# A change to a kernel

A Trainium2 kernel in raw Bass. Each change is traced through the code before it is run; then its result is given, and at the end why.

## The inputs

From the reference program:

~~~python
kernel_name = 'mk_adaln_d2_jaxref_r8_079e14'
~~~

The reference program's inputs, by name, type and shape:

~~~text
L0_attn_x: float32 [16, 512, 128]
L0_attn_A: float32 [128, 16, 16]
L0_attn_Bp: float32 [128, 16]
L0_attn_Cp: float32 [128, 16]
L0_attn_Dp: float32 [128]
L0_attn_Wg: float32 [128, 128]
L0_attn_bg: float32 [128]
L0_attn_gamma: float32 [128]
L0_attn_beta: float32 [128]
L0_ffn_gate_w: float32 [128, 8]
L0_ffn_gate_b: float32 [8]
L0_ffn_expert_w: float32 [8, 128, 128]
L0_ffn_expert_b: float32 [8, 128]
L0_c: float32 [16, 128]
L0_wmod: float32 [128, 768]
L1_attn_Wq: float32 [128, 128]
L1_attn_bq: float32 [128]
L1_attn_Wk: float32 [128, 128]
L1_attn_bk: float32 [128]
L1_attn_Wv: float32 [128, 128]
L1_attn_bv: float32 [128]
L1_attn_Wo: float32 [128, 128]
L1_attn_bo: float32 [128]
L1_ffn_norm_scale: float32 [128]
L1_ffn_gate_w: float32 [128, 8]
L1_ffn_gate_b: float32 [8]
L1_ffn_mlp1_w: float32 [8, 128, 512]
L1_ffn_mlp1_b: float32 [8, 512]
L1_ffn_mlp2_w: float32 [8, 256, 128]
L1_ffn_mlp2_b: float32 [8, 128]
L1_c: float32 [16, 128]
L1_wmod: float32 [128, 768]
~~~

## The kernel

This version passes the check below. Parts that the changes do not touch are left out, as marked.

~~~python
from contextlib import ExitStack
import concourse.bass as bass
from concourse import mybir
from concourse.alu_op_type import AluOpType as ALU
F32 = mybir.dt.float32
BF16 = mybir.dt.bfloat16
I32 = mybir.dt.int32
U32 = mybir.dt.uint32
ACT = mybir.ActivationFunctionType
AX = mybir.AxisListType
P = 128
D = 128
C = 4
N = 16
R = 8
# ... lines 16 to 18 left out
E = 8
I2 = 512
# ... lines 21 to 29 left out
def build(nc, a, out):
    B = a["x"].shape[0]
    NI = B // U
    TILES = B * C
# ... lines 34 to 37 left out
    with ctx:
        def sb(name, shape, dt=F32, scope=ctx):
            names_used.append(name)
            return scope.enter_context(nc.sbuf_tensor(f"{name}_{len(names_used)}", shape, dt))
        phase_sems = []
        passed = nc.alloc_semaphore(name="passed")
        def sem(name):
            phase_sems.append(nc.alloc_semaphore(name=name))
            return phase_sems[-1]
# ... lines 47 to 49 left out
        def wait(eng, semaphore, value):
            eng.wait_ge(semaphore, value)
# ... lines 52 to 56 left out
        ps = ctx.enter_context(nc.psum_tensor("ps", [P, 8, 512], F32))
# ... lines 58 to 65 left out
        xg = sb("xg", [P, D, TILES])
# ... lines 67 to 74 left out
        with ExitStack() as sc:
# ... lines 76 to 79 left out
            GQ = G // FOURS
# ... lines 81 to 161 left out
            with nc.Block() as block:
# ... lines 163 to 213 left out
                def _(dve):
# ... lines 215 to 287 left out
                    for lv in range(LEVELS):
                        m = 1 << lv
                        for q in range(FOURS):
# ... lines 291 to 293 left out
                            gs = slice(GQ * q, GQ * (q + 1))
# ... lines 295 to 337 left out
                def _(act):
# ... lines 339 to 342 left out
                    def modulation():
                        act.wait_ge(s_modT, 1)
                        for j in range(8):
                            last = nc.scalar.activation(mod_t[:, j, :], ps[:, 6, 16 * j:16 * j + B], ACT.Copy,
                                                        bias=float(j in (CA0, CB0, CA1)))
# ... lines 348 to 366 left out
                    for lv in range(LEVELS):
# ... lines 368 to 370 left out
                        for q in range(FOURS):
                            slot = FOURS * lv + q
                            gs = slice(GQ * q, GQ * (q + 1))
# ... lines 374 to 382 left out
                    def modulated(b):
# ... lines 384 to 386 left out
                        nc.scalar.activation(h_t[b % U][:, :], ps[:, TURN + b % 2, :], ACT.Identity,
                                             bias=mod_t[:, SA0, b:b + 1], scale=mod_t[:, CA0, b:b + 1]).then_inc(s_h, 1)
# ... lines 389 to 403 left out
                def _(pe):
# ... lines 405 to 459 left out
                    def final(n):
                        bank = FIN + n % 2
# ... lines 462 to 496 left out
        with ExitStack() as sc:
# ... lines 498 to 529 left out
                def exists(self, v):
                    return not isinstance(self.i, int) or 0 <= self.i * U + v < G
                def done(self, name, v):
                    if self.exists(v):
                        self.eng.wait_ge(s2[name], self.value(U, v + 1))
# ... lines 535 to 541 left out
            with nc.Block() as block:
# ... lines 543 to 553 left out
                def _(act):
                    def body(g, steps):
                        for v in steps:
                            if g.exists(v - 4):
                                g.done("out_ps", v - 4)
                                nc.scalar.activation(g.channels(v - 4), ps[:, 4 + v % U, 0:R * TS].rearrange("p (r t) -> p r t", r=R), ACT.Copy).then_inc(s_yc, 1)
# ... lines 560 to 637 left out
        with ExitStack() as sc:
# ... lines 639 to 646 left out
            which = sb("which", [K3, 2], scope=sc)
# ... lines 648 to 683 left out
            def exists(w):
                return 0 <= w < B
            def done(eng, name, w):
                if exists(w):
                    eng.wait_ge(s[name], w + 1)
# ... lines 689 to 691 left out
            def expert(eng, name, w, e):
                w, e = w + e // E, e % E
                if exists(w):
                    eng.wait_ge(s[name], w * E + e + 1)
            with nc.Block() as block:
                @block.sync
                def _(sp):
# ... lines 699 to 703 left out
                    sp.dma_start(gw0[:, :], a["gw0"]).then_inc(s["weights"], 16)
                    sp.dma_start(gb0[:, 0, :], a["gb0"].partition_broadcast(P)).then_inc(s["weights"], 16)
                    for j in range(3):
                        sp.dma_start(ebf[j * E:(j + 1) * E, :], a["eb0"]).then_inc(s["weights"], 16)
                    sp.dma_start(ew0[:, :, :], a["ew0"]).then_inc(s["weights"], 16)
# ... lines 709 to 785 left out
                def _(act):
# ... lines 787 to 795 left out
                    def norm_y(w):
                        if exists(w):
                            done(act, "y_shift", w)
                            done(act, "joined", w - 2)
                            for c in range(C):
                                t = w * C + c
                                last = nc.scalar.activation(yn[w % 2][:, c, :], features_of(t), ACT.Identity, bias=shift_y[:, t:t + 1],
                                                            scale=rs_y[:, t:t + 1])
                            last.then_inc(s["y_normed"], 1)
                    def norm_x(w):
                        if exists(w):
                            done(act, "x_shift", w)
                            done(act, "turned", w - 2)
                            for c in range(C):
                                t = w * C + c
                                last = nc.scalar.activation(xn[w % 2][:, c, :], x_tok[:, t, :], ACT.Identity, bias=shift_x[:, t:t + 1],
                                                            scale=rs_x[:, t:t + 1])
                            last.then_inc(s["normed"], 1)
                    def feat(w):
                        if exists(w):
                            done(act, "turned", w)
                            expert(act, "masked", w - W, E - 1)
                            nc.scalar.activation(f_t[w % W][:, :], ps[:, TURN, :], ACT.Identity, bias=mod_t[:, SB0, w:w + 1],
                                                 scale=mod_t[:, CB0, w:w + 1]).then_inc(s["feat"], 1)
                    def hot_half(w):
                        if exists(w):
                            done(act, "hot_ps", w)
                            landed(act, s_kept, w - W)
                            nc.scalar.activation(hot_b[w % W][:, :], ps[0:K3, HOT, :], ACT.Copy).then_inc(s["hot_b"], 1)
                    def scaled(w):
                        if exists(w):
                            expert(act, "product", w, E - 1)
                            done(act, "moe_ps", w - 2)
                            nc.scalar.activation(moe_t[w % 2][:, :], ps[:, w % 2, :], ACT.Copy, scale=mod_t[:, GB0, w:w + 1]).then_inc(s["moe_t"], 1)
# ... lines 830 to 850 left out
                def _(dve):
# ... lines 852 to 878 left out
                    def best(w):
                        if exists(w):
                            done(dve, "lg_ps", w)
                            nc.vector.tensor_tensor(logit[:, :, :], ps[:, LOGIT, 0:C * E].rearrange("p (t e) -> p t e", e=E),
                                                    gb0[:, :, :].to_broadcast([P, C, E]), ALU.add).then_inc(s["lg"], 1)
# ... lines 884 to 904 left out
                    def bias_pieces():
                        dve.wait_ge(s["weights"], 6 * 16)
# ... lines 907 to 953 left out
                def _(pe):
# ... lines 955 to 982 left out
                    def bias(w):
# ... lines 984 to 992 left out
                    pe.wait_ge(s["weights"], 6 * 16)
# ... lines 994 to 1004 left out
                    product(6, 6); product(6, 7); bias(7); product(7, 0); turn(10); product(7, 1); logits(9); product(7, 2); product(7, 3)
                    turn_back(6); product(7, 4); product(7, 5); turn_hot(9); product(7, 6); product(7, 7); bias(8); product(8, 0)
                    turn(11); product(8, 1); logits(10); product(8, 2); product(8, 3); turn_back(7); product(8, 4); product(8, 5)
                    turn_hot(10); product(8, 6); product(8, 7); bias(9); product(9, 0); turn(12); product(9, 1); logits(11); product(9, 2)
                    product(9, 3); turn_back(8); product(9, 4); product(9, 5); turn_hot(11); product(9, 6); product(9, 7); bias(10)
                    product(10, 0); turn(13); product(10, 1); logits(12); product(10, 2); product(10, 3); turn_back(9); product(10, 4)
                    product(10, 5); turn_hot(12); product(10, 6); product(10, 7); bias(11); product(11, 0); turn(14); product(11, 1)
                    logits(13); product(11, 2); product(11, 3); turn_back(10); product(11, 4); product(11, 5); turn_hot(13)
                    product(11, 6); product(11, 7); bias(12); logits(14); product(12, 0); product(12, 1); product(12, 2); turn(15)
                    turn_back(11); product(12, 3); turn_hot(14); logits(15); product(12, 4); product(12, 5); product(12, 6)
                    product(12, 7); bias(13); turn_hot(15); product(13, 0); product(13, 1); product(13, 2); product(13, 3); product(13, 4)
                    product(13, 5); product(13, 6); turn_back(12); product(13, 7); bias(14); product(14, 0); product(14, 1)
                    product(14, 2); product(14, 3); product(14, 4); product(14, 5); product(14, 6); product(14, 7); bias(15)
# ... lines 1018 to 1020 left out
        QK = 2 * D
        VE = HD + 1
        PAY = D + 4
        S = 2
        SP = S * P
        CAP = B * C * P + SP
# ... lines 1027 to 1035 stand in the diff
        NP = BT // V
        parts = nc.dram_tensor("parts", [(2 * TILES + S * BT) * P, D], F32).ap()
        number = sb("number", [P, BT])
        cnt = sb("cnt", [P, E])
        cnti = sb("cnti", [P, E], I32)
        nti = sb("nti", [P, E], I32)
        ntile = sb("ntile", [P, E])
        upto = sb("upto_e", [P, E])
        first = sb("first", [P, E])
        step = sb("step", [P, E])
        last_tile = sb("last_tile", [P, 1])
        surplus = sb("surplus", [P, BT])
        beside = sb("beside", [P, BT, S])
        expert = sb("expert", [P, BT])
        row = sb("row", [P, BT])
        meta = sb("meta", [P, BT], I32)
        digits = sb("digits", [P, NP, V])
        packf = sb("packf", [P, NP])
        packs = sb("packs", [P, NP], I32)
        base = sb("base", [P, E])
        far = sb("far", [P, S, PAY])
        with ExitStack() as sc:
# ... lines 1058 to 1064 left out
            ns = sb("ns", [P, 1], scope=sc)
# ... lines 1066 to 1073 left out
            which = sb("which", [3, 2], scope=sc)
# ... lines 1075 to 1087 left out
            qk = [sb(f"qk{j}", [P, 2, C * P], scope=sc) for j in range(2)]
            ex = sb("ex", [P, 2, C * P], scope=sc)
            lg = sb("lg", [P, 2, C * P], scope=sc)
# ... lines 1091 to 1113 left out
            place = sb("place", [P, C], scope=sc)
# ... lines 1115 to 1118 left out
            slot0 = sb("slot0", [P, E], scope=sc)
            rank = sb("rank", [P, C, E], scope=sc)
            sel = sb("sel", [P, 2, C, E], scope=sc)
            pos = sb("pos", [P, 2, C], scope=sc)
            posu = [sb(f"posu{j}", [P, 2, C], U32, scope=sc) for j in range(2)]
            names = ("first", "weights", "slots", "heads", "split", "init", "nrm0", "turned", "feat", "k_ps", "q_ps", "v_ps", "v", "abs_k", "abs_q", "relu_k", "relu_q",
# ... lines 1125 to 1131 stand in the diff
            counts = sb("counts", [P, E], I32, scope=sc)
            ge, gst = (q[:, :, :].rearrange("p e t -> p (e t)")[:, 0:BT * E].rearrange("p (b e) -> p b e", e=E) for q in qc)
            SCATTERS = 2 * C
            NUM = 4
            Q_PS, K_PS, V_PS = 5, 6, 7
            DEN, X_TURN, STATE = 5, 5, 5
            WO, SPREAD, PAY_TURN, RANK = 6, 6, 6, 6
            BACK, K1, LOGIT = 7, 7, 7
            GROUPS = P // (2 * H)
# ... lines 1141 to 1152 stand in the diff
            act_t = [f_t[v][:, :].rearrange("p (f t) -> p f t", f=2) for v in range(2)]
            yw = [(h4 + gx)[v // 2][:, S * (v % 2):S * (v % 2 + 1), :] for v in range(V)]
            own = sb("own", [P, 4, V, S], scope=sc)
            dest = sb("dest", [P, V, S], U32, scope=sc)
            Q = 8
            flat = [q[:, :, :].rearrange("p a b -> p (a b)") for q in qk + [ex, lg, qc[0]]] + [kvb[:, q * HD * D:(q + 1) * HD * D] for q in range(KB)]
            part = [q.rearrange("p (c j d) -> p c j d", c=C, j=2) for q in flat]
            gates = payb[:, 0:B * D].rearrange("p (b d) -> p b d", d=D)
            s_part = [sem(f"p5_part{q}") for q in range(Q)]
            s_gate = sem("p5_gates")
            s_sum = sem("p5_sum")
# ... lines 1164 to 1170 stand in the diff
            s_out = [sem(f"p4_out{v}") for v in range(V)]
            class Tiles:
                def __init__(self, eng, i):
                    self.eng, self.i, self.made = eng, i, {}
                def value(self, per, k):
                    if isinstance(self.i, int):
# ... lines 1177 to 1180 left out
                def exists(self, v):
                    return not isinstance(self.i, int) or 0 <= self.i * V + v < BT
                def done(self, name, v, alone=False):
                    if self.exists(v):
                        (hold if alone else wait)(self.eng, m[name], self.value(V, v + 1))
                def landed(self, sems, v, per=1):
                    if self.exists(v):
                        wait(self.eng, sems[v % V], self.value(16 * per, 16 * per * (v // V) + 16 * per))
                def grouped(self, name, v, per=1, k=1, alone=False):
                    if self.exists(v):
                        (hold if alone else wait)(self.eng, m[name], self.value(per * V // GT, per * (v // GT) + k))
# ... lines 1192 to 1195 left out
                def packed(self, ahead=0):
                    i = self.i + ahead
                    at = slice(i, i + 1) if isinstance(i, int) else bass.ds(i, 1)
                    return self.eng.value_load(packs[0:1, at], min_val=0, max_val=E ** V - 1)
                def expert(self, packed, v):
                    return self.eng.snap((packed >> (3 * v)) & (E - 1), min_val=0, max_val=E - 1)
# ... lines 1202 to 1206 left out
            def need(eng, name, count):
                if count > seen.get((eng, name), 0):
                    eng.wait_ge(s[name], count)
                    seen[eng, name] = count
            def exists(w):
                return 0 <= w < B
# ... lines 1213 to 1222 left out
            with nc.Block() as block:
                @block.sync
                def _(sp):
                    sp.dma_start(bkf[:, :], a["bqkv"][D:QK].partition_broadcast(3)).then_inc(s["first"], 16)
                    sp.dma_start(wqkv[:, :], a["Wqkv_t"]).then_inc(s["first"], 16)
                    sp.dma_start(b2f, a["b2"].rearrange("e d -> (e d)").partition_broadcast(3)).then_inc(m["bias"], 16)
                    with nc.allow_non_contiguous_dma(reason="one number per partition"):
                        sp.dma_start(bq[:, :], a["bqkv"][0:D].rearrange("(p o) -> p o", o=1)).then_inc(s["first"], 16)
# ... lines 1231 to 1233 left out
                        sp.dma_start(ns[:, :], a["ns"].rearrange("(p o) -> p o", o=1)).then_inc(s["weights"], 16)
                    wo_by_slot = a["Wo_t"].rearrange("(h e) d -> h e d", e=HD)
                    for e in range(HD):
                        sp.dma_start(wo[e * H:(e + 1) * H, :], wo_by_slot[:, e, :]).then_inc(s["slots"], 16)
                    sp.wait_ge(s["heads"], 1)
                    sp.dma_start(gw[:, 0:E], a["gw1"]).then_inc(s["weights"], 16)
                    sp.dma_start(gb[:, 0, :], a["gb1"].partition_broadcast(P)).then_inc(s["weights"], 16)
                    def load(w):
                        sp.dma_start(rows[w % W][:, :, :], rows_dram[w:w + 1, 2 * D:5 * D].rearrange("o (j d) -> (o j) d", d=D).partition_broadcast(P)).then_inc(
# ... lines 1243 to 1253 stand in the diff
                        need(sp, "gx", w - W + 1)
                        load(w)
                    for u in range(W):
                        sp.wait_ge(s_rows[u], 16 * (B // W))
                    sp.wait_ge(s["place"], 1)
                    for e in range(E // 2):
# ... lines 1260 to 1283 stand in the diff
                    for b in range(B):
                        if b >= Q:
                            sp.wait_ge(s_total, b - Q + 1)
                        sp.dma_start(part[b % Q][:, :, :, :].rearrange("p c j d -> p (c j d)"), both[:, b, :]).then_inc(s_part[b % Q], 16)
                    for q in range(Q):
# ... lines 1289 to 1347 left out
                def _(act):
# ... lines 1349 to 1351 left out
                    def variance_log(w):
                        if exists(w):
# ... lines 1354 to 1357 left out
                            nc.scalar.activation(rv[w % 2][:, :], mv[w % 2][:, :, 1], ACT.Ln, bias=eps[:, :]).then_inc(s["lv"], 1)
                    def variance_root(w):
                        if exists(w):
                            need(act, "lv", w + 1)
                            nc.scalar.activation(rv[w % 2][:, :], rv[w % 2][:, :], ACT.Exp, scale=-0.5).then_inc(s["rs"], 1)
                    def square_log(w):
                        if exists(w):
                            need(act, "sq", w + 1)
                            need(act, "pay", w - 1)
                            nc.scalar.activation(rm[w % 2][:, :], ms[w % 2][:, :], ACT.Ln, bias=eps[:, :], scale=1.0 / D).then_inc(s["me"], 1)
                    def square_root(w):
                        if exists(w):
                            need(act, "me", w + 1)
                            nc.scalar.activation(rm[w % 2][:, :], rm[w % 2][:, :], ACT.Exp, scale=-0.5).then_inc(s["rm"], 1)
                    def payload(w):
                        if exists(w):
# ... lines 1374 to 1378 left out
                            nc.scalar.activation(pay[w % PB][:, :, D:D + 1], place[:, :].unsqueeze(2), ACT.Copy, bias=float(2 * C * P * w)).then_inc(s["pay"], 1)
# ... lines 1380 to 1385 left out
                    def abs_queries(w):
                        if exists(w):
                            if w == 0:
                                act.wait_ge(s["first"], 3 * 16)
                            need(act, "q_ps", w + 1)
                            need(act, "sub", w)
                            nc.scalar.activation(ex[:, 0, :], ps[:, Q_PS, :], ACT.Abs, bias=bq[:, :]).then_inc(s["abs_q"], 1)
                    def abs_keys(w):
                        if exists(w):
                            need(act, "k_ps", w + 1)
                            need(act, "sub", w)
                            nc.scalar.activation(ex[:, 1, :], ps[:, K_PS, :], ACT.Abs).then_inc(s["abs_k"], 1)
                    def relu_queries(w):
                        if exists(w):
                            if w == 0:
                                act.wait_ge(s["first"], 3 * 16)
# ... lines 1402 to 1404 left out
                            nc.scalar.activation(qk[w % 2][:, 0, :], ps[:, Q_PS, :], ACT.Relu, bias=bq[:, :]).then_inc(s["relu_q"], 1)
                    def relu_keys(w):
                        if exists(w):
# ... lines 1408 to 1411 left out
                            nc.scalar.activation(qk[w % 2][:, 1, :], ps[:, K_PS, :], ACT.Relu).then_inc(s["relu_k"], 1)
                    def values(w):
                        if exists(w):
# ... lines 1415 to 1417 left out
                            nc.scalar.activation(v1[w % 2][:, :, 0:HD, :].rearrange("p c e h -> p c h e"),
                                                 ps[:, V_PS, :].rearrange("p (c h e) -> p c h e", c=C, h=H), ACT.Copy).then_inc(s["v"], 1)
                    def exponentials(w):
                        if exists(w):
                            need(act, "abs_k", w + 1)
                            need(act, "abs_q", w + 1)
                            nc.scalar.activation(ex[:, :, :], ex[:, :, :], ACT.Exp, scale=-1.0).then_inc(s["exp"], 1)
                    def ones_added(w):
                        if exists(w):
                            need(act, "exp", w + 1)
                            need(act, "qk", w)
                            nc.scalar.activation(lg[:, :, :], ex[:, :, :], ACT.Copy, bias=1.0).then_inc(s["u1"], 1)
                    def spread(w):
                        if exists(w):
                            need(act, "spread_ps", w + 1)
                            need(act, "att", w)
                            nc.scalar.activation(rb[:, :], ps[:, SPREAD, :], ACT.Copy).then_inc(s["spread"], 1)
                    def projected(w):
                        if exists(w):
# ... lines 1437 to 1439 left out
                            nc.scalar.activation(wom[:, :], ps[:, WO, :], ACT.Identity, bias=mod_t[:, GA_BO, w:w + 1],
                                                 scale=mod_t[:, GA1, w:w + 1]).then_inc(s["wo_t"], 1)
                    def weigh(w):
                        if exists(w):
# ... lines 1444 to 1448 left out
                            nc.scalar.activation(pay[w % PB][:, :, D + 1:D + 2], idf[:, 1, :].unsqueeze(2), ACT.Copy).then_inc(s["labels"], 1)
                            need(act, "ee", w + 1)
                            nc.scalar.activation(wts[:, 2, :], wts[:, 1, :], ACT.Copy, bias=1.0).then_inc(s["e1"], 1)
                    def logarithm(w):
                        if exists(w):
                            need(act, "cor", w + 1)
                            nc.scalar.activation(lg[:, :, :], lg[:, :, :], ACT.Ln).then_inc(s["ln"], 1)
# ... lines 1456 to 1463 left out
                    def feat(w):
                        if exists(w):
# ... lines 1466 to 1469 left out
                            nc.scalar.activation(f_t[w % 2][:, :], ps[:, X_TURN, :], ACT.Identity, bias=mod_t[:, SA1, w:w + 1],
                                                 scale=mod_t[:, CA1, w:w + 1]).then_inc(s["feat"], 1)
                    def normed(w):
                        if exists(w):
# ... lines 1474 to 1476 left out
                            for c in range(C):
                                last = nc.scalar.activation(h4[w % 2][:, c, :], tile(w, c), ACT.Identity, bias=sh[w % 2][:, c:c + 1], scale=rv[w % 2][:, c:c + 1])
                            last.then_inc(s["normed"], 1)
                    def logits_kept(w):
                        if exists(w):
# ... lines 1482 to 1492 stand in the diff
                            need(act, "lg_ps", w)
                            nc.scalar.activation(p_t[:, :], ps[:, PAY_TURN, :], ACT.Copy).then_inc(s["pay_t"], 1)
                    nc.scalar.preload_act_table_set("natural_log_exp_and_others")
                    for n in range(B + 8):
                        abs_keys(n - 3)
# ... lines 1498 to 1510 left out
                        weigh(n - 8)
                        spread(n - 4)
                        payload(n - 7)
                        turned_pay(n - 7)
                        norm0(n)
# ... lines 1516 to 1530 stand in the diff
                    need(act, "qk", B)
                    def turned(t, v):
# ... lines 1533 to 1561 stand in the diff
                                t.landed(s_out, v - 2 - V, S)
                                t.done("y_ps", v - 2)
                                for c in range(S):
                                    last = nc.scalar.activation(yw[u][:, c, :], ps[:, 6 + v % 2, c * D:(c + 1) * D], ACT.Copy, scale=own[:, 2, u, c:c + 1])
                                last.then_inc(m["yw"], 1)
                    passes(act, body, back=2)
# ... lines 1568 to 1572 left out
                def _(dve):
# ... lines 1574 to 1580 left out
                    nc.vector.memset(far[:, :, :], 0.0).then_inc(s["padrow"], 1)
                    dve.wait_ge(s["init"], 2)
                    dve.wait_ge(s["first"], 3 * 16)
# ... lines 1584 to 1592 left out
                    dve.wait_ge(m["bias"], 16)
                    for j in range(2):
                        nc.vector.tensor_copy(b2h[:, :], b2f[:, :]).then_inc(m["split"], 1)
                        dve.wait_ge(m["split"], 3 * j + 1)
                        nc.vector.tensor_scalar(b2r[:, :], b2h[:, :], which[:, j:j + 1], None, ALU.mult).then_inc(m["split"], 1)
                        dve.wait_ge(m["split"], 3 * j + 2)
                        nc.vector.tensor_tensor(b2f[:, :], b2f[:, :], b2r[:, :], ALU.subtract).then_inc(m["split"], 1)
                        dve.wait_ge(m["split"], 3 * j + 3)
                    nc.vector.tensor_copy(b2x[0:3, :], b2f[:, :]).then_inc(m["split"], 1)
                    dve.wait_ge(s["weights"], 3 * 16)
                    nc.vector.tensor_scalar(gw[:, :], gw[:, :], ns[:, :], None, ALU.mult)
                    dve.wait_ge(s["padrow"], 1)
                    nc.vector.memset(far[:, :, D:D + 1], NOWHERE)
                    nc.vector.memset(far[:, :, D + 1:D + 2], -1.0).then_inc(s["padrow"], 1)
                    for c in range(C):
                        nc.vector.tensor_scalar(place[:, c:c + 1], k("token")[:, 0:1], float(2 * C), float(2 * c), ALU.mult, ALU.add)
                    nc.vector.tensor_copy(earlier[:, :], k("before"))
# ... lines 1610 to 1640 left out
                    def correction(w):
                        if exists(w):
                            need(dve, "u1", w + 1)
                            nc.vector.scalar_tensor_tensor(ex[:, :, :], lg[:, :, :], -1.0, ex[:, :, :], ALU.add, ALU.subtract).then_inc(s["cor"], 1)
                    def corrected(w):
                        if exists(w):
# ... lines 1647 to 1649 left out
                            nc.vector.tensor_tensor(qk[w % 2][:, :, :], qk[w % 2][:, :, :], ex[:, :, :], ALU.subtract).then_inc(s["sub"], 1)
                    def softplus(w):
                        if exists(w):
                            need(dve, "sub", w + 1)
                            need(dve, "ln", w + 1)
                            nc.vector.tensor_tensor(qk[w % 2][:, :, :], qk[w % 2][:, :, :], lg[:, :, :], ALU.add).then_inc(s["qk"], 1)
                    def first_cum(w):
                        if exists(w):
                            need(dve, "k1", w + 1)
                            need(dve, "den", w)
                            nc.vector.tensor_tensor(qd[:, :], ps[:, K1, :], qk[w % 2][:, 0, :], ALU.mult).then_inc(s["qd"], 1)
                    def states(w):
                        if exists(w):
# ... lines 1663 to 1667 left out
                            nc.vector.tensor_tensor(skv[w % 2][:, :, :, :], state_ps(), mask, ALU.mult).then_inc(s["ds"], 1)
# ... lines 1669 to 1711 left out
                    def logits(w):
                        if exists(w):
                            need(dve, "lg_back", w + 1)
                            need(dve, "idx", w)
                            nc.vector.tensor_tensor(logit[:, :, :], ps[:, LOGIT, 0:P].rearrange("p (t e) -> p t e", t=C)[:, :, 0:E],
                                                    gb[:, :, :].to_broadcast([P, C, E]), ALU.add).then_inc(s["lg"], 1)
# ... lines 1718 to 1749 left out
                    def ranked(w):
                        if exists(w):
                            need(dve, "rank_ps", w + 1)
                            need(dve, "sel", w)
                            nc.vector.tensor_tensor(rank[:, :, :], ps[:, RANK, 0:C * E].rearrange("p (e t) -> p t e", e=E),
                                                    slot0[:, :].unsqueeze(1).to_broadcast([P, C, E]), ALU.add).then_inc(s["rank"], 1)
                    def placed(w):
                        if exists(w):
                            need(dve, "rank", w + 1)
                            need(dve, "pos", w)
                            nc.vector.tensor_tensor(sel[:, :, :, :], hot[:, :, :, :], rank[:, :, :].unsqueeze(1).to_broadcast([P, 2, C, E]), ALU.mult).then_inc(s["sel"], 1)
# ... lines 1761 to 1763 left out
                            need(dve, "sel", w + 1)
                            need(dve, "posu", w)
                            nc.vector.tensor_reduce(pos[:, :, :], sel[:, :, :, :], AX.X, ALU.add).then_inc(s["pos"], 1)
                            need(dve, "p1", w + 1)
                            nc.vector.scalar_tensor_tensor(to[:, :, D + 3], wts[:, 1, :], -1.0, to[:, :, D + 2], ALU.add, ALU.mult).then_inc(s["extra"], 1)
                            need(dve, "pos", w + 1)
                            if w >= 2:
# ... lines 1771 to 1779 stand in the diff
                        dve.wait_ge(s["beside"], 2)
                        nc.vector.tensor_scalar(beside[:, :, 0], beside[:, :, 0], k("token")[:, 0:1], None, ALU.add).then_inc(s["beside"], 1)
                    for n in range(B + 5):
                        weighted(n - 1, 0)
                        denominators(n - 1)
# ... lines 1785 to 1809 left out
                    nc.vector.tensor_tensor(base[:, :], ps[:, RANK, 0:E], slot0[:, :], ALU.add).then_inc(s["base"], 1)
                    need(dve, "base", 1)
                    nc.vector.tensor_copy(counts[:, :], base[:, :]).then_inc(s["place"], 1)
                    n = [0]
                    def link(ins):
                        n[0] += 1
                        ins.then_inc(s["plan"], 1)
                        dve.wait_ge(s["plan"], n[0])
# ... lines 1818 to 1841 left out
                    nc.vector.tensor_copy(meta[:, :], row[:, :]).then_inc(s["place"], 1)
                    dve.wait_ge(s["plan"], n[0])
# ... lines 1844 to 1848 left out
                    def weights_and_places(t, v):
                        gs_, tiles = slice(v, v + GT), t.at(v, GT)
                        for u in range(v, v + GT):
                            t.landed(s_in, u)
                            t.landed(s_out, u - V, S)
                        of_tile = expert[:, tiles].unsqueeze(2).to_broadcast([P, GT, S])
# ... lines 1855 to 1860 left out
                        t.done("yw", v + GT - 1 - V)
# ... lines 1862 to 1865 left out
                        nc.vector.tensor_tensor(own[:, 1, gs_, :], own[:, 1, gs_, :], beside[:, tiles, :], ALU.min).then_inc(m["own"], 1)
                        t.grouped("own", v, 4, 4)
                        nc.vector.tensor_copy(dest[:, gs_, :], own[:, 1, gs_, :]).then_inc(m["dest"], 1)
                    def product(t, v):
                        if t.exists(v):
                            t.done("y_ps", v - 2)
# ... lines 1872 to 1892 stand in the diff
                    passes(dve, body)
                    def summed(b):
                        dve.wait_ge(s_part[b % Q], 16 * (b // Q + 1))
                        nc.vector.tensor_tensor(part[b % Q][:, :, 0, :], part[b % Q][:, :, 0, :], part[b % Q][:, :, 1, :], ALU.add).then_inc(s_sum, 1)
                    def scaled(b):
# ... lines 1898 to 1904 left out
                    for b in range(B):
                        summed(b)
                        scaled(b)
                        total(b)
                @block.tensor
                def _(pe):
                    issued = dict.fromkeys(("turned", "queries", "states", "denominators", "keys", "spread", "projected", "turn_pay", "ranks", "values", "first_cum", "back", "logits", "logits_back"), 0)
                    def keys(w):
                        if exists(w):
                            if w == 0:
                                pe.wait_ge(s["first"], 3 * 16)
# ... lines 1916 to 1930 left out
                    def queries(w):
                        if exists(w):
                            if w == 0:
                                pe.wait_ge(s["first"], 3 * 16)
# ... lines 1935 to 1942 left out
                    def values(w):
                        if exists(w):
                            if w == 0:
                                pe.wait_ge(s["first"], 3 * 16)
# ... lines 1947 to 2073 left out
                    def states(w):
                        if exists(w):
                            if w == 0:
                                pe.wait_ge(s["weights"], 3 * 16)
# ... lines 2078 to 2093 left out
                    def ranks(w):
                        if exists(w):
# ... lines 2096 to 2107 left out
                            nc.tensor.matmul(to, one[:, :], upto_now[w % 2][:, :, 0:C], start=False, stop=True).then_inc(s["rank_ps"], 1)
                    def logits(w):
                        if exists(w):
                            if w == 0:
                                pe.wait_ge(s["weights"], 3 * 16)
# ... lines 2113 to 2158 left out
                    need(pe, "rank", B)
                    nc.tensor.matmul(ps[:, RANK, 0:E], one[:, :], upto_now[(B - 1) % 2][:, :, C], start=True, stop=True).then_inc(s["totals"], 1)
                    pe.wait_ge(s["place"], 2)
# ... lines 2162 to 2164 left out
                    need(pe, "base", 1)
                    def turn(t, v):
                        if t.exists(v):
                            t.done("x_t", v - 2)
                            t.landed(s_in, v)
                            for c in range(S):
                                last = nc.tensor.transpose(ps[:, v % 2, c * P:(c + 1) * P], xt[:, v % V, c, 0:D], ident)
                            last.then_inc(m["x_ps"], 1)
                    def body(t, steps):
                        packed = before = None
                        for v in steps:
                            if v == 0 and isinstance(t.i, int) and t.i == 0:
                                turn(t, 0)
                            turn(t, v + 1)
# ... lines 2179 to 2189 stand in the diff
                            if v == 1 and t.exists(0):
                                packed = t.packed()
                            if t.exists(v - 2):
                                e = t.expert(packed, v - 2) if v >= 2 else t.expert(before, v - 2 + V)
                                if isinstance(t.i, int) and t.i == 0 and v == 2:
                                    pe.wait_ge(m["weights"], 16)
# ... lines 2196 to 2198 left out
                                nc.tensor.matmul(ps[:, 6 + v % 2, 0:S * D].rearrange("p (c d) -> p c d", c=S), one[:, :],
                                                 b2x[:, bass.ds(e * D, D)].unsqueeze(1).to_broadcast([P, S, D]), start=True, stop=False)
                                for c in range(S):
                                    to = ps[:, 6 + v % 2, c * D:(c + 1) * D]
                                    for j in range(2):
                                        last = nc.tensor.matmul(to, act_t[v % 2][:, j, c * P:(c + 1) * P], w2[:, bass.ds(e * (2 * D) + j * D, D)],
# ... lines 2205 to 2213 left out
        before=q[:, None] < q[None],
# ... lines 2215 to 2223 left out
def layouts(i):
# ... lines 2225 to 2228 left out
    w1, b1 = i["L1_ffn_mlp1_w"], i["L1_ffn_mlp1_b"]
    tiles = i["L0_attn_x"].shape[0] * C
    return dict(
# ... lines 2232 to 2242 left out
        ns=i["L1_ffn_norm_scale"], gw1=i["L1_ffn_gate_w"], gb1=i["L1_ffn_gate_b"],
        w1=np.concatenate([w1[:, :, 0::2], w1[:, :, 1::2]], 2).transpose(1, 0, 2),
        b1=np.concatenate([b1[:, 0::2], b1[:, 1::2]], 1),
# ... lines 2246 to 2260 left out
~~~

## The check

Each version is built for the chip and then run in the instruction-level simulator with its race detector on. The run must end, and the outputs must be finite and agree with the reference within bounds. A version can fail by a data race, a semaphore race, a deadlock, NaN or inf, wrong values, a read of memory that it has not written, or a refusal by the build. The simulator fills memory that was never written with NaN and refuses most reads of bytes that still belong to an earlier tile. The race detector takes semaphore waits and drains, with what follows from them, as order. Queue order serves between TensorE's matmuls and transposes, except in the row-tile case below; on another engine it does not order a compute instruction's write after an earlier compute instruction's read, whatever the distance. It also counts as data races, when nothing orders them, two engines on one PSUM bank and 32-partition quadrant, reads included; two matmuls from different row tiles of one tiling mode into one bank and quadrant; and two Pool instructions in which different Q7 cores both read or both write the same 16 partitions, the cores being counted from each operand's start partition. A wait on an engine's compute instruction covers its earlier compute instructions. Most reads of SBUF or PSUM bytes last written under another tensor's name are refused, padding included.

## Change 1, to the kernel above

~~~diff
--- before.py
+++ after.py
@@ -1027,9 +1027,7 @@
         rows_of = nc.dram_tensor("rows_of", [E * CAP, PAY], F32).ap()
         I1 = I2 // 2
         NF = I2 // P
-        WB = I2 + NF
-        room = xg[:, :, :].rearrange("p d t -> p (d t)") if D * TILES >= E * WB + 2 * E * D else sb("room", [P, E * WB + 2 * E * D])
-        w1b1 = room[:, 0:E * WB]
+        room = xg[:, :, :].rearrange("p d t -> p (d t)")
         V = 8
         GT = 4
         BT = -(-(2 * TILES // S + E - 1) // V) * V
@@ -1125,7 +1123,7 @@
                      "exp", "u1", "cor", "sub", "ln", "qk", "kv", "tri", "qc", "red", "k1", "qd", "st_ps", "ds", "skv", "den", "rden", "spread_ps", "spread",
                      "att", "fold_ps", "fold", "folded", "wo", "wo_t", "wo_ps", "x3", "st", "mv", "lv", "rs", "sh", "me", "rm", "normed", "cb", "h4", "sq",
                      "pay", "pay_ps", "pay_t", "gx", "x4", "lg_ps", "lg_t", "lg_back", "lg", "max", "idx", "idf", "hot", "ed", "ee", "e1", "p1", "taken", "counted", "carried",
-                     "rank_ps", "rank", "sel", "pos", "posu", "extra", "labels", "totals", "base", "place", "pads", "experts", "plan", "padrow", "beside", "scaled")
+                     "rank_ps", "rank", "sel", "pos", "posu", "extra", "labels", "totals", "base", "place", "pads", "experts", "plan", "padrow", "beside")
             s = {nm: sem(f"p3_{nm}") for nm in names}
             s_rows = [sem(f"p3_rows{u}") for u in range(W)]
             s_scat = [sem(f"p3_scattered{j}") for j in range(PB)]
@@ -1141,12 +1139,16 @@
             DP = 2 * H * (C - 1)
             w2 = sb("w2", [P, E * 2 * D], scope=sc)
             b2x = sb("b2x", [P, E * D], BF16, scope=sc)
-            b2f, b2r = (room[0:3, E * WB + q * E * D:E * WB + (q + 1) * E * D] for q in range(2))
+            b2f, b2r = (room[0:3, q * E * D:(q + 1) * E * D] for q in range(2))
             b2h = sb("b2h", [3, E * D], BF16, scope=sc)
             LAG = 3
             xt = kvb[:, 0:V * S * PAY].rearrange("p (v c d) -> p v c d", v=V, c=S)
             x_t = [qd[:, v * SP:(v + 1) * SP] for v in range(2)]
-            w1c = [q[:, :, :].rearrange("p j t -> p (j t)")[:, 0:WB] for q in (ex, lg)]
+            WC = 4
+            w1c = [(ex, lg)[j // 2][:, j % 2, :] for j in range(WC)]
+            b1 = sb("b1", [P, E * NF], scope=sc)
+            limit = sb("limit", [P, 1], scope=sc)
+            s_w1 = [sem(f"p4_weights{j}") for j in range(WC)]
             glu = [qk[0][:, v, :].rearrange("p (f t) -> p f t", f=2) for v in range(2)]
             lin = [qk[1][:, v, :].rearrange("p (f t) -> p f t", f=2) for v in range(2)]
             gs = [nrm0[v][:, :, :].rearrange("p c d -> p (c d)").rearrange("p (f t) -> p f t", f=2) for v in range(2)]
@@ -1164,7 +1166,7 @@
             s_scaled = sem("p5_scaled")
             s_total = sem("p5_total")
             s_done = sem("p5_out")
-            moe_names = ("weights", "x_ps", "x_t", "w1c", "h_ps", "glu", "lin", "gs", "a",
+            moe_names = ("weights", "x_ps", "x_t", "hg_ps", "h_ps", "glu", "lin", "gs", "a",
                      "y_ps", "yw", "second", "own", "dest", "split", "bias")
             m = {nm: sem(f"p4_{nm}") for nm in moe_names}
             s_in = [sem(f"p4_rows{v}") for v in range(V)]
@@ -1243,11 +1245,9 @@
                             s_rows[w % W], 16)
                     for w in range(W):
                         load(w)
-                    by_expert = w1b1.rearrange("p (e i) -> p e i", i=WB)
-                    sp.dma_start(by_expert[:, :, 0:I2], a["w1"]).then_inc(s["experts"], 16)
                     with nc.allow_non_contiguous_dma(reason="biases by feature"):
                         for f in range(NF):
-                            sp.dma_start(by_expert[:, :, I2 + f], a["b1"][:, f * P:(f + 1) * P].rearrange("e p -> p e")).then_inc(s["experts"], 16)
+                            sp.dma_start(b1[:, :].rearrange("p (e f) -> p e f", f=NF)[:, :, f], a["b1"][:, f * P:(f + 1) * P].rearrange("e p -> p e")).then_inc(s["experts"], 16)
                     sp.dma_start(number[:, :], a["numbers"][0:BT].partition_broadcast(P)).then_inc(s["experts"], 16)
                     sp.dma_start(w2[:, :], a["w2"].rearrange("p e k d -> p (e k d)")).then_inc(m["weights"], 16)
                     for w in range(W, B):
@@ -1260,24 +1260,33 @@
                         row = sp.value_load(counts[0:1, e:e + 1], min_val=e * CAP, max_val=(e + 1) * CAP - SP)
                         sp.dma_start(rows_of[bass.ds(row, SP), :].rearrange("(p c) d -> p c d", c=S), far[:, :, :]).then_inc(s["pads"], 16)
                     sp.wait_ge(s["pads"], 16 * E)
-                    sp.wait_ge(s["experts"], (2 + NF) * 16)
+                    sp.wait_ge(s["experts"], (1 + NF) * 16)
                     for j in range(PB):
                         sp.wait_ge(s_scat[j], 16 * SCATTERS * (B // PB))
                     sp.wait_ge(s["place"], 2)
                     need(sp, "tri", B * C)
                     need(sp, "pay_ps", B)
+                    need(sp, "sub", B)
+                    need(sp, "ln", B)
+                    need(sp, "qk", B)
                     def body(t, steps):
+                        packed = t.packed() if t.exists(0) else None
                         for v in steps:
                             at = t.row(v)
                             t.done("x_ps", v - V, alone=True)
                             t.grouped("dest", v - V, alone=True)
                             sp.dma_start(xt[:, v, :, :], rows_of[bass.ds(at, SP), :].rearrange("(p c) d -> p c d", c=S)).then_inc(s_in[v], 16)
+                            e = t.expert(packed, v)
+                            t.done("h_ps", v - WC)
+                            sp.dma_start(w1c[v % WC], a["w1"][:, bass.ds(e, 1), :].rearrange("p e i -> p (e i)")).then_inc(s_w1[v % WC], 16)
                         if isinstance(t.i, int) and t.i == 0:
                             sp.dma_start(gates[:, :, :], rows_dram[:, 4 * D:5 * D].partition_broadcast(P)).then_inc(s_gate, 16)
                     passes(sp, body)
                     sp.wait_ge(m["weights"], 16)
                     for v in range(V):
                         sp.wait_ge(s_in[v], 16 * NP)
+                    for j in range(WC):
+                        sp.wait_ge(s_w1[j], 16 * (BT // WC))
                     for v in range(V):
                         sp.wait_ge(s_out[v], 16 * S * NP)
                     both = parts[0:2 * TILES * P, :].rearrange("(b p c j) d -> p b (c j d)", p=P, c=C, j=2)
@@ -1482,11 +1491,6 @@
                             need(act, "lg_ps", w + 1)
                             need(act, "lg_back", w)
                             nc.scalar.activation(lg_t[:, :], ps[:, LOGIT, 0:P], ACT.Copy).then_inc(s["lg_t"], 1)
-                    def scaled_weights(q):
-                        need(act, "experts", (2 + NF) * 16)
-                        act.wait_ge(s["weights"], 3 * 16)
-                        by_e = w1b1.rearrange("p (e i) -> p e i", i=WB)[:, 2 * q:2 * q + 2, 0:I2]
-                        nc.scalar.activation(by_e, by_e, ACT.Copy, scale=ns[:, :]).then_inc(s["scaled"], 1)
                     def turned_pay(w):
                         if exists(w):
                             need(act, "pay_ps", w + 1)
@@ -1516,15 +1520,13 @@
                         abs_queries(n - 2)
                         normed(n - 6)
                         relu_queries(n - 2)
-                        if 5 <= n - 2 <= 8:
-                            scaled_weights(n - 2 - 5)
                     act.wait_ge(s["place"], 1)
                     act.wait_ge(s["padrow"], 2)
                     for e in range(E // 2, E):
                         row = act.value_load(counts[0:1, e:e + 1], min_val=e * CAP, max_val=(e + 1) * CAP - SP)
                         act.dma_start(rows_of[bass.ds(row, SP), :].rearrange("(p c) d -> p c d", c=S), far[:, :, :]).then_inc(s["pads"], 16)
                     act.wait_ge(s["place"], 2)
-                    need(act, "scaled", E // 2)
+                    act.wait_ge(s["weights"], 3 * 16)
                     need(act, "den", B)
                     need(act, "turned", B)
                     need(act, "x4", B)
@@ -1533,29 +1535,27 @@
                         if t.exists(v):
                             t.done("h_ps", v - 2)
                             t.done("x_ps", v)
-                            nc.scalar.activation(x_t[v % 2][:, :], ps[:, v % 2, 0:SP], ACT.Copy).then_inc(m["x_t"], 1)
-                    def own_weights(t, packed, v):
-                        if t.exists(v):
-                            e = t.expert(packed, v % V)
-                            t.done("h_ps", v - 2)
-                            t.done("lin", v - 2)
-                            nc.scalar.activation(w1c[v % 2][:, :], w1b1[:, bass.ds(e * WB, WB)], ACT.Copy).then_inc(m["w1c"], 1)
+                            nc.scalar.activation(x_t[v % 2][:, :], ps[:, v % 2, 0:SP], ACT.Copy, scale=ns[:, :]).then_inc(m["x_t"], 1)
+                    ahead = [act.value_load(packs[0:1, 0:1], min_val=0, max_val=E ** V - 1)]
                     def body(t, steps):
-                        first = isinstance(t.i, int) and t.i == 0
-                        packed = t.packed() if t.exists(0) else None
-                        following = None
+                        packed = ahead.pop() if ahead else None
                         for v in steps:
-                            if v == 0 and first:
-                                own_weights(t, packed, 0)
+                            if v == 0 and isinstance(t.i, int) and t.i == 0:
                                 turned(t, 0)
                             turned(t, v + 1)
-                            own_weights(t, packed if v + 1 < V else following, v + 1)
                             if t.exists(v):
+                                e = t.expert(packed, v)
+                                bank = 2 + 2 * (v % 2)
+                                t.done("hg_ps", v)
+                                for f in range(2):
+                                    last = nc.scalar.activation(glu[v % 2][:, f, :], ps[:, bank, f * SP:(f + 1) * SP], ACT.Relu,
+                                                                bias=b1[:, bass.ds(e * NF + f, 1)], scale=-1.0)
+                                last.then_inc(m["glu"], 1)
                                 t.done("a", v - 2)
                                 t.done("glu", v)
-                                nc.scalar.activation(gs[v % 2][:, :, :], glu[v % 2][:, :, :], ACT.Gelu_apprx_sigmoid).then_inc(m["gs"], 1)
+                                nc.scalar.activation(gs[v % 2][:, :, :], glu[v % 2][:, :, :], ACT.Gelu_apprx_sigmoid, bias=limit[:, :], scale=-1.0).then_inc(m["gs"], 1)
                             if v == V - 3 and t.exists(V):
-                                following = t.packed(1)
+                                ahead.append(t.packed(1))
                             if t.exists(v - 2):
                                 u = (v - 2) % V
                                 t.grouped("dest", v - 2)
@@ -1771,9 +1771,12 @@
                                 dve.wait_ge(s_scat[(w - 2) % PB], 16 * SCATTERS * ((w - 2) // PB + 1))
                             nc.vector.tensor_copy(posu[w % 2][:, :, :], pos[:, :, :]).then_inc(s["posu"], 1)
                     def numbers():
-                        dve.wait_ge(s["experts"], (2 + NF) * 16)
-                        lin_bias = w1b1.rearrange("p (e i) -> p e i", i=WB)[:, :, I2 + NF // 2:WB]
+                        dve.wait_ge(s["experts"], (1 + NF) * 16)
+                        lin_bias = b1[:, :].rearrange("p (e f) -> p e f", f=NF)[:, :, NF // 2:NF]
                         nc.vector.tensor_scalar(lin_bias, lin_bias, 1.0, None, ALU.add)
+                        glu_bias = b1[:, :].rearrange("p (e f) -> p e f", f=NF)[:, :, 0:NF // 2]
+                        nc.vector.tensor_scalar(glu_bias, glu_bias, -1.0, 7.0, ALU.mult, ALU.add)
+                        nc.vector.memset(limit[:, :], 7.0)
                         nc.vector.tensor_scalar(beside[:, :, 0], number[:, :], float(SP), float(2 * TILES * P), ALU.mult, ALU.add).then_inc(s["beside"], 1)
                         dve.wait_ge(s["beside"], 1)
                         nc.vector.tensor_scalar(beside[:, :, 1], beside[:, :, 0], k("token")[:, 1:2], None, ALU.add).then_inc(s["beside"], 1)
@@ -1872,21 +1875,22 @@
                             t.done("lin", v)
                             t.done("gs", v)
                             nc.vector.scalar_tensor_tensor(act_t[v % 2][:, :, :], lin[v % 2][:, :, :], -6.0, gs[v % 2][:, :, :], ALU.max, ALU.mult).then_inc(m["a"], 1)
+                    need(dve, "place", 2)
+                    ahead = [dve.value_load(packs[0:1, 0:1], min_val=0, max_val=E ** V - 1)]
                     def body(t, steps):
+                        packed = ahead.pop() if ahead else None
                         for v in steps:
                             if t.exists(v):
+                                e = t.expert(packed, v)
                                 bank = 2 + 2 * (v % 2)
-                                t.done("gs", v - 2)
                                 t.done("h_ps", v)
-                                for f in range(2):
-                                    last = nc.vector.tensor_scalar(glu[v % 2][:, f, :], ps[:, bank, f * SP:(f + 1) * SP], w1c[v % 2][:, I2 + f:I2 + f + 1], 7.0,
-                                                                   ALU.add, ALU.min)
-                                last.then_inc(m["glu"], 1)
                                 t.done("a", v - 2)
                                 for f in range(2):
-                                    last = nc.vector.tensor_scalar(lin[v % 2][:, f, :], ps[:, bank + 1, f * SP:(f + 1) * SP], w1c[v % 2][:, I2 + 2 + f:I2 + 3 + f], 8.0,
-                                                                   ALU.add, ALU.min)
+                                    last = nc.vector.tensor_scalar(lin[v % 2][:, f, :], ps[:, bank + 1, f * SP:(f + 1) * SP],
+                                                                   b1[:, bass.ds(e * NF + 2 + f, 1)], 8.0, ALU.add, ALU.min)
                                 last.then_inc(m["lin"], 1)
+                            if v == V - 3 and t.exists(V):
+                                ahead.append(t.packed(1))
                             product(t, v)
                             if t.exists(v) and v % GT == 0:
                                 weights_and_places(t, v)
@@ -2179,11 +2183,15 @@
                             if t.exists(v):
                                 bank = 2 + 2 * (v % 2)
                                 t.done("x_t", v)
-                                t.done("w1c", v)
+                                if t.exists(v):
+                                    wait(pe, s_w1[v % WC], 16 * ((t.i * V + v) // WC + 1))
                                 t.done("lin", v - 2)
+                                t.done("glu", v - 2)
                                 for f in range(NF):
-                                    last = nc.tensor.matmul(ps[:, bank + f // 2, (f % 2) * SP:(f % 2 + 1) * SP], w1c[v % 2][:, f * P:(f + 1) * P], x_t[v % 2][:, :],
+                                    last = nc.tensor.matmul(ps[:, bank + f // 2, (f % 2) * SP:(f % 2 + 1) * SP], w1c[v % WC][:, f * P:(f + 1) * P], x_t[v % 2][:, :],
                                                             start=True, stop=True)
+                                    if f == 1:
+                                        last.then_inc(m["hg_ps"], 1)
                                 last.then_inc(m["h_ps"], 1)
                             if v == 0 and t.exists(-1):
                                 before = t.packed(-1)
~~~

### Trace

1. Hunks in order.
- Allocation: `WB` and `w1b1` go; `room` is always `xg`.
- Names: `scaled` leaves `names`.
- Buffers: `b2f`, `b2r` move to column 0 of `room`. `w1c` becomes four `[P,512]` halves of `ex` and `lg`. New are `b1` `[P,32]`, `limit` `[P,1]` and four `s_w1`.
- `moe_names`: `w1c` becomes `hg_ps`.
- SP start: the `w1` load goes; biases land in `b1`.
- SP loop: `experts` count `(1+NF)*16`; three new `need`s; one `w1` slice loaded per tile; final `s_w1` waits.
- ACT: `scaled_weights` and `own_weights` go; `x_t` is scaled by `ns`; Relu from bank 2/4 into `glu`; Gelu with `limit`.
- DVE: `numbers` also forms `glu_bias` and `limit`; the body drops `glu` and takes its bias from `b1`.
- PE: waits `s_w1` and `glu(v-2)`; increments `hg_ps` after f=1.

2. Sizes. B=16, TILES=64, so `xg` has 128·64 = 8192 columns. The old need was 8·516+2048 = 6176, so `room` was already `xg`. `b2f` and `b2r` now take columns 0..2047 of the same tensor. Nothing else is put in `room` any more, and the old weights filled those columns in the same phase. BT: 2·64/2+7 = 71, rounded up to 72; NP = 9. SBUF grows by 132 bytes of data per partition, so no sum is needed.

3. Count on `experts`: four bias DMAs plus `number` is five, so 80 = (1+4)·16. SP and `numbers` both use that value. The ACT wait at the old count leaves with its block.

4. Is `b1` ready before its first read? `numbers` waits 80, then DVE writes columns 2,3 and 0,1 of each expert, which are disjoint, then `limit`. ACT waits `place` 2, and DVE has the new `need(dve, "place", 2)`. That increment sits on `tensor_copy(meta...)`, later on DVE than the loop, and a wait on it covers earlier DVE instructions. The call of `numbers` is left out; its `beside` result is consumed in this body. `ns` is covered by `act.wait_ge(s["weights"], 3 * 16)`.

5. Are the values the same? Before: glu = min(h+b, 7). Now `glu_bias` = 7−b, Relu gives max(7−h−b, 0), and Gelu takes 7 minus that, which is min(h+b, 7). The Trainium skill's ScalarE page puts scale and bias before the function, as used here. Rounding near 7 is about 5e-7. The `ns` scale moves from rows of w1 to partitions of `x_t`, and both are the feature axis. The products agree.

6. First DMA into `ex` and `lg`. Last readers of `ex` are Exp, `ones_added`, `correction` and `corrected`; `sub` B closes them. `lg` is read by `correction`, `logarithm` and `softplus`; `ln` B and `qk` B close them. For v=0..3 no `h_ps` wait exists and none is needed. For v=4, `h_ps(0)` releases slot 0. PE had waited `s_w1[0]` ≥16 before that matmul, so only one DMA per semaphore is in flight. Tile 40 waits 16·(40//4+1)=176; tile 71 waits 288 = 16·18, SP's closing count. The full multiple of 16 is the landing condition stated by the DMA page of the Trainium skill. Later `part` DMAs into `ex` and `lg` follow all `s_out` waits, which follow every `h_ps`.

7. PSUM. At v=2 PE rewrites banks 2 and 3: `lin(0)` frees bank 3, and the new `glu(0)` wait frees bank 2, now read by ACT. At v=3 the same holds for banks 4 and 5. `hg_ps` fires on f=1, the last matmul into the glu bank; then PE writes bank+1 while ACT reads bank. DVE reads bank+1 after `h_ps(v)`. `x_ps` uses 0,1 and y uses 6,7, so no bank is shared.

8. The DVE wait `gs(v-2)` before writing `glu` is gone. Does ACT's Relu at v overwrite `glu[v%2]` while its own Gelu at v−2 still reads it? Queue order does not settle that. `hg_ps(v)` reaches only `glu(v-2)`, which precedes the Gelu. At step v−1, however, ACT executes `t.done("glu", v)` for tile v−1. That Relu follows Gelu v−2 on ACT, so the wait covers it. For v=2, the wait for `glu(1)` covers `gs(0)`. Closed. `gs` overwrites wait `a(v-2)`, which the ACT body retains; `lin` overwrites wait the same on DVE.

9. Deadlock. PE at v needs `x_t(v)`, made in ACT step v−1 after `h_ps(v-2)`, and `s_w1(v)`, issued after `h_ps(v-4)`. PE's `turn(v+1)` needs row tile v+1, which SP issues after waiting `h_ps(v-4)`. DVE at v=4 waits rows 4..7; row 7 follows `h_ps(2)` on SP, already done. ACT needs `a(v-2)`, which needs only `gs(v-2)` and earlier results. No cycle is found. At the end, tile 71 asks nothing of 72; `t.exists(V)` stops the look-ahead.

10. Expert selection. SP reloads `t.packed()` each pass. ACT and DVE now carry a Python list `ahead`: pop at entry, append at v=5. If every pass is traced with an integer `i`, pass 1 pops packs[1], pass 4 pops packs[4], pass 8 pops packs[8]; the ACT trailing pass pops nothing and reads no expert. If `passes` traces a run-time loop once, the popped register would keep its pre-loop value and later passes would take wrong biases. `Tiles` allows both kinds of `i`; the body of `passes` is left out. The new `t.i * V + v` in PE's wait also does plain arithmetic on `i`, outside `t.value`, which is at home with integers. This remains open, and no printed line shows a run-time loop being taken for nine passes.

11. Operand legality. `b1[:, bass.ds(e * NF + f, 1)]` is a `[P,1]` SBUF operand at a register offset, for ACT bias and for a DVE scalar. `[P,1]` pointers are ordinary there, and f32 columns are aligned. Whether a register may hold that address the Trainium skill does not say. Register offsets are already used in tensor operands and DMAs. The `w1` slice has a static-size 512-column destination. Semaphores grow by three.

12. Weighing: data orders, banks, counts and arithmetic close. The riskiest new access is the Relu write into `glu`, closed by `t.done("glu", v)` of the preceding tile. The remaining doubts are the carried `ahead` register, which would give wrong values under a run-time loop, and the register-held bias operand. The printed lines establish neither as a fault, so the forecast is a pass with moderate confidence.

Verdict before the run: it passes the check (chance of passing: 64 in 100).

### Result

The version passed the check. It also gave the right result on a Trainium2 chip.

## Why change 1 passed

A near version failed with a data race:

~~~text
RaceCondition: Single-core race (core 0)
READ(packs_136) without proper synchronization with prior op WRITE(packs_136) which is DVE instruction #1589, but this READ is only synchronized with DVE instructions through #1588.
Prior Instruction I-13762 : DVE TensorCopy wait:S[p3_plan]>=14 out=[dt.int32@packs_136_set:[[9, 128], [1, 9]]] in=[dt.float32@packf_135_set:[[9, 128], [1, 9]]] 
Current Instruction I-13769 : DVE TensorLoad wait:S[p3_q_ps]>=16 out=[R[DVE_tmp_load_packs_136_13768]] in=[dt.int32@packs_136_set:[[9, 1], [1, 1]]] 
~~~

From that version to this one:

~~~diff
--- before.py
+++ after.py
@@ -1876,4 +1876,5 @@
                             t.done("gs", v)
                             nc.vector.scalar_tensor_tensor(act_t[v % 2][:, :, :], lin[v % 2][:, :, :], -6.0, gs[v % 2][:, :, :], ALU.max, ALU.mult).then_inc(m["a"], 1)
+                    need(dve, "place", 2)
                     ahead = [dve.value_load(packs[0:1, 0:1], min_val=0, max_val=E ** V - 1)]
                     def body(t, steps):
~~~

The easiest place to break was a new reader of `packs`. Before the change the printed code has ACT and PE load it, after `act.wait_ge(s["place"], 2)` and `pe.wait_ge(s["place"], 2)`. The change adds a load on SP, after `sp.wait_ge(s["place"], 2)`, and one on DVE, which writes `packs`: `ahead = [dve.value_load(packs[0:1, 0:1], ...)]`.

Being on the same engine does not order that load. In the near version, without `need(dve, "place", 2)`, the message names DVE TensorCopy #1589 writing `packs` and the DVE TensorLoad reading it, synchronized only through #1588. The `plan` wait is evidently not enough: the writer itself waits for `plan` at 14, and the load is covered only up to the instruction before it.

The added line waits for the second `place` increment, on `nc.vector.tensor_copy(meta[:, :], row[:, :])`. By the stated check, a wait on a compute instruction covers that engine's earlier compute instructions. The `packs` copy stands in left-out code, likely before the `meta` copy; the pass agrees.

The rule comes from the message and the check. The Trainium skill's VectorE page likewise says that the DRAIN does not make a same-engine read-after-write safe, though it measured compute operands, not a register load. The near version on a chip: not run.

The trace in hindsight. The forecast was right. One sentence of step 8 is false, though its conclusion holds: `hg_ps(v)` reaches more than `glu(v-2)`. PE waits `t.done("x_t", v)` before those matmuls, and ACT makes that `x_t` in step v−1, after the Gelu of v−2, so `hg_ps(v)` already covers that Gelu. The printed hazards were closed by steps 6, 7 and 8: `sub`, `ln` and `qk` before the first weight DMA, the `glu(v-2)` wait before a bank is rewritten, and the preceding tile's `glu` wait before the Relu. The recounts hold: 132 bytes, 80 on `experts`, 176 and 288 on `s_w1`.

The gap is that the trace never asked what orders DVE's first load of `packs`. Step 4 quoted the deciding `need(dve, "place", 2)`, but only for `b1`; step 10 studied which value is popped, not when it was written.

The result settles the doubts of steps 10 and 11 for this version: right values with `ahead`, and the register-held bias accepted. Step 10 rested on the left-out `passes`, step 4 on the left-out call of `numbers`.

To carry over. When a change makes an engine load a register from a buffer that a compute instruction of the same engine writes, find a semaphore wait whose increment sits on that write or a later compute instruction of the engine, or an explicit drain between the two; an earlier count in the chain does not cover it.
